# A change to a kernel

A Trainium2 kernel in raw Bass. Each change is traced through the code before it is run; then its result is given, and at the end why.

## The inputs

From the reference program:

~~~python
kernel_name = 'mk_gnn_ffn_d4_gnn_r32_0f6aa9'
~~~

The reference program's inputs, by name, type and shape:

~~~text
x: float32 [3125, 256]
src: int32 [53125]
dst: int32 [53125]
edge_attr_64: float32 [53125, 64]
edge_type_8: int32 [53125]
L0_gnn_g0: float32 [256]
L0_gnn_b0: float32 [256]
L0_gnn_W1a: float32 [256, 256]
L0_gnn_b1a: float32 [256]
L0_gnn_g1: float32 [256]
L0_gnn_bt1: float32 [256]
L0_gnn_W1b: float32 [256, 256]
L0_gnn_b1b: float32 [256]
L0_gnn_W2a: float32 [256, 256]
L0_gnn_b2a: float32 [256]
L0_gnn_g2: float32 [256]
L0_gnn_bt2: float32 [256]
L0_gnn_W2b: float32 [256, 256]
L0_gnn_b2b: float32 [256]
L0_ffn_W_fx: float32 [256, 512]
L0_ffn_b_fx: float32 [512]
L0_ffn_W_x: float32 [256, 512]
L0_ffn_b_x: float32 [512]
L0_ffn_W_slice: float32 [64, 64]
L0_ffn_b_slice: float32 [64]
L0_ffn_W_q: float32 [64, 64]
L0_ffn_W_k: float32 [64, 64]
L0_ffn_W_v: float32 [64, 64]
L0_ffn_W_out: float32 [512, 256]
L0_ffn_b_out: float32 [256]
L0_ffn_temperature: float32 [1, 8, 1, 1]
L1_gnn_W: float32 [256, 256]
L1_gnn_att_src: float32 [4, 64]
L1_gnn_att_dst: float32 [4, 64]
L1_gnn_bias: float32 [256]
L1_gnn_lin_w: float32 [256, 256]
L1_gnn_lin_b: float32 [256]
L1_ffn_Wr: float32 [256, 8]
L1_ffn_br: float32 [8]
L1_ffn_ln_g: float32 [8, 256]
L1_ffn_ln_b: float32 [8, 256]
L1_ffn_W1: float32 [8, 256, 1024]
L1_ffn_b1: float32 [8, 1024]
L1_ffn_W2: float32 [8, 1024, 256]
L1_ffn_b2: float32 [8, 256]
L2_gnn_W1: float32 [256, 576]
L2_gnn_b1: float32 [256]
L2_gnn_W2: float32 [256, 256]
L2_gnn_b2: float32 [256]
L2_gnn_W_ih: float32 [768, 256]
L2_gnn_b_ih: float32 [768]
L2_gnn_W_hh: float32 [768, 256]
L2_gnn_b_hh: float32 [768]
L2_ffn_router_w: float32 [32, 256]
L2_ffn_router_b: float32 [32]
L2_ffn_W1: float32 [32, 256, 64]
L2_ffn_b1: float32 [32, 64]
L2_ffn_W2: float32 [32, 64, 256]
L2_ffn_b2: float32 [32, 256]
L3_gnn_basis: float32 [4, 256, 256]
L3_gnn_w_comp: float32 [8, 4]
L3_gnn_bias: float32 [256]
L3_ffn_router_w1: float32 [256, 128]
L3_ffn_router_b1: float32 [128]
L3_ffn_router_w2: float32 [128, 6]
L3_ffn_router_b2: float32 [6]
L3_ffn_expert_w1: float32 [6, 256, 256]
L3_ffn_expert_b1: float32 [6, 256]
L3_ffn_expert_w2: float32 [6, 256, 256]
L3_ffn_expert_b2: float32 [6, 256]
L3_ffn_expert_w3: float32 [6, 256, 256]
L3_ffn_expert_b3: float32 [6, 256]
~~~

## The kernel

This version passes the check below. Parts that the changes do not touch are left out, as marked.

~~~python
from contextlib import ExitStack
import numpy as np
import concourse.bass as bass
from concourse import mybir
ALU = mybir.AluOpType
ACT = mybir.ActivationFunctionType
F32 = mybir.dt.float32
BF16 = mybir.dt.bfloat16
F16 = mybir.dt.float16
I32 = mybir.dt.int32
U32 = mybir.dt.uint32
AX = mybir.AxisListType.X
P = 128
D = 256
KD = D // P
N = 3125
NT = -(-N // P)
NP = NT * P
# ... lines 19 to 25 left out
U = 5
# ... lines 27 to 34 left out
ROWS = 8192
RING = 4
# ... lines 37 to 43 left out
    def __init__(self, eng, sem):
        self.eng, self.sem, self.base, self.k = eng, sem, 0, 0
    def at(self, base):
        self.base, self.k = base, 0
# ... lines 48 to 53 left out
    def __init__(self, nc):
        self.nc, self.ctx, self.handles = nc, ExitStack(), []
        Stage.number += 1
    def __enter__(self):
        return self
    def sem(self, name):
        self.handles.append(self.nc.alloc_semaphore(f"{name}_{Stage.number}"))
        return self.handles[-1]
    def sems(self, name, n):
        return [self.sem(f"{name}{i}") for i in range(n)]
    def block(self):
        return self.ctx.enter_context(self.nc.Block())
# ... lines 66 to 80 left out
def tile_at(buf, t, a=0, b=D):
    return buf[:, bass.ds(t, 1), a:b].rearrange("p o d -> p (o d)")
# ... lines 83 to 88 left out
    def __init__(self, nc, eng, tn):
        self.nc, self.eng, self.tn, self.tiles = nc, eng, tn, None
# ... lines 91 to 118 left out
def setup_memory(nc, ctx):
# ... lines 120 to 124 left out
    m.X = sb("residual", [P, NT, D])
    m.XN = sb("normed", [P, NT, D])
    m.XT = sb("normed_T", [P, KD, NP])
    m.BIG = sb("wide", [P, NT * AW + 2 * NT * D])
    m.AGG = view(m.BIG, 0, NT, AW)
    m.BB = view(m.BIG, NT * AW, 2 * NT * D)
    m.WS = sb("work", [P, 7168])
    m.PS = ctx.enter_context(nc.psum_tensor("ps", [P, 8, 512], F32))
# ... lines 133 to 136 left out
    m.before = sb("before", [P, P])
# ... lines 138 to 155 left out
    m.forth, m.back = sb("forth", [P, 2, NT], I32), sb("back", [P, 2, NT], I32)
# ... lines 157 to 169 left out
    m.rows_in = nc.dram_tensor("rows_in", (ROWS + 2 * P, D), F32).ap()
    m.rows_out = nc.dram_tensor("rows_out", (ROWS, D), F32).ap()
    m.table = nc.dram_tensor("table", (NP, D), F32).ap()
    m.table_gat = nc.dram_tensor("table_gat", (NP, D + 4), F32).ap()
    m.edge_rows = nc.dram_tensor("edge_rows", (P * WT, D + 4), F32).ap()
    m.table_rel = nc.dram_tensor("table_rel", (8 * NP, D), F32).ap()
# ... lines 176 to 179 left out
        block = st.block()
        @block.sync
        def _(sp):
            for k in range(3):
                sp.dma_start(m.keys[k], columns[k]).then_inc(m.keys_loaded, 16)
        @block.scalar
        def _(act):
            act.dma_start(m.X[:], x.rearrange("(t p) d -> p t d", p=P)).then_inc(m.x_loaded, 16)
# ... lines 188 to 251 left out
        block = st.block()
# ... lines 253 to 265 left out
        def _(pool):
            nc.gpsimd.memset(pick[0:2 * LOW].rearrange("p b t -> p (b t)"), 0.0).then_inc(initial, 1)
            nc.gpsimd.memset(parts[0:2 * LOW], 0.0).then_inc(initial, 1)
            nc.gpsimd.memset(ones[0:NT, :], 1.0).then_inc(initial, 1)
            nc.gpsimd.iota(slot, [[0, ET]], base=WT * P, channel_multiplier=1,
                           allow_small_or_imprecise_dtypes=True).then_inc(initial, 1)
        @block.scalar
        def _(act):
            act.wait_ge(initial, 4)
            nc.scalar.mul(pick[0:NT], m.ident[0:NT, 0:NT].unsqueeze(2).to_broadcast([NT, NT, P]), 256.0)
            low = slice(LOW, LOW + NT)
            nc.scalar.copy(pick[low], m.ident[low, low].unsqueeze(2).to_broadcast([NT, NT, P])).then_inc(picked, 1)
# ... lines 278 to 344 left out
def place_edges(nc, m, attr):
    HALF = NP // 2
    R = SG
    with Stage(nc) as st:
# ... lines 349 to 351 left out
        arrived, sent = st.sems("arrived", RING), st.sems("sent", RING)
        records = view(m.WS, 0, RING * SG, EA + 4)
        both = view(m.BB, 0, ET)
# ... lines 355 to 368 left out
        block = st.block()
        @block.scalar
        def _(act):
            act.wait_ge(edged, 1)
            for t in range(ET):
                if t >= R:
                    act.wait_ge(used, t - R + 1)
                nc.scalar.activation(wide[:, t % R, 0:WP], m.iotah[:, 0:WP], ACT.Sign, bias=edge[:, t:t + 1]
                                     ).then_inc(stepped, 1)
        @block.gpsimd
        def _(pool):
            pool.wait_ge(m.rec_blanked, 16 * -(-WP // (BLANK // 4)))
            pool.wait_ge(m.rows_blanked, 16 * ((ROWS + 2 * P) // (P * 6)))
            send_groups(nc, pool, m, records, range(PLACED), arrived, sent, filled)
        @block.sync
        def _(sp):
            for g in range(PLACED):
                if g >= RING:
                    sp.wait_ge(sent[g % RING], g // RING * 16 * SG)
                load_group(sp, attr, records, g, g % RING, arrived)
            for u in range(RING):
                sp.wait_ge(sent[u], len(range(u, PLACED, RING)) * 16 * SG)
# ... lines 391 to 436 left out
def load_group(sp, attr, records, g, u, arrived, size=SG):
    sp.dma_start(records[:, u * size:(u + 1) * size, 0:EA],
                 attr.rearrange("(t p) c -> p t c", p=P)[:, bass.ds(g * size, size), :]).then_inc(arrived[u], 16)
def send_groups(nc, pool, m, records, groups, arrived, sent, filled, size=SG, after=None):
    RING = len(sent)
    nc.gpsimd.memset(records[:, :, EA + 2:EA + 4], 0.0).then_inc(filled, 1)
    pool.wait_ge(filled, 1)
    for n, g in enumerate(groups):
# ... lines 445 to 453 left out
        for k in range(size):
            t = g * size + k
            nc.gpsimd.indirect_dma_start(m.rec2, bass.IndirectOffsetOnAxis(ap=m.record[:, t:t + 1], axis=0),
                                         records[:, u * size + k, :], None).then_inc(sent[u], 16)
        if after is not None:
            after(n)
def blank_records(nc, pool, m, buf, blanked, stored):
# ... lines 461 to 467 left out
    for n, w in enumerate(range(0, WP, BLANK)):
# ... lines 469 to 473 left out
def blank_rows(nc, pool, m, buf, blanked, stored):
    X = 6
    blank = view(buf, 0, X * D)
    nc.gpsimd.memset(blank, 0.0).then_inc(blanked, 1)
    pool.wait_ge(blanked, 1)
    r = m.rows_in.rearrange("(b p x) d -> b p (x d)", p=P, x=X)
# ... lines 480 to 489 stand in the diff
        came = st.sems("came", NT if picks else 0)
        stats, mv = view(m.WS, 0, NT, 6), view(m.WS, NT * 6, NT, 2)
# ... lines 492 to 498 stand in the diff
                for k in range(picks):
# ... lines 500 to 505 stand in the diff
            def results(t):
                dve.wait_ge(came[t], 16 * picks)
                at = src[:, t, :]
                if not shared:
                    v.tensor_tensor(at, at, got[0][:, t, :], ALU.add).then_inc(whole, 1)
                    return
                v.scalar_tensor_tensor(at, got[0][:, t, :], m.gate[:, t, 4:5], at, ALU.mult, ALU.add).then_inc(half, 1)
                dve.wait_ge(half, t + 1)
                v.scalar_tensor_tensor(at, got[1][:, t, :], m.gate[:, t, 5:6], at, ALU.mult, ALU.add
                                       ).then_inc(whole, 1)
            def moments(g):
                tiles = range(g * U, g * U + U)
                for t in tiles:
                    if picks:
                        results(t)
                        dve.wait_ge(whole, t + 1)
                    ins = v.bn_stats(stats[:, t, :], src[:, t, :])
                c.step(ins)
                for t in tiles:
                    ins = v.bn_aggr(mv[:, t, :], stats[:, t, :])
                c.step(ins)
                mine = slice(g * U, g * U + U)
                v.tensor_scalar(rstd[:, mine], mv[:, mine, 1], EPS, None, ALU.add).then_inc(vared, 1)
            def normal(g):
# ... lines 530 to 532 left out
                v.scalar_tensor_tensor(shift[:, mine], mv[:, mine, 0], -1.0, rstd[:, mine], ALU.mult, ALU.mult
                                       ).then_inc(shifted, 1)
                dve.wait_ge(shifted, g + 1)
                for t in range(g * U + BY_ACT, g * U + U):
                    v.tensor_scalar(dst[:, t, :], src[:, t, :], rstd[:, t:t + 1], shift[:, t:t + 1], ALU.mult, ALU.add
                                    ).then_inc(normed_v, 1)
            if ready is not None:
                dve.wait_ge(ready, 16)
            moments(0)
# ... lines 542 to 562 stand in the diff
                nc.scalar.activation(rstd[:, mine], rstd[:, mine], ACT.Sqrt).then_inc(rooted, 1)
                if g:
                    evict((g - 1) * U)
                    evict((g - 1) * U + 1)
                act.wait_ge(shifted, g + 1)
                for t in range(g * U, g * U + BY_ACT):
                    nc.scalar.activation(dst[:, t, :], src[:, t, :], ACT.Identity, bias=shift[:, t:t + 1],
                                         scale=rstd[:, t:t + 1]).then_inc(normed_a, 1)
                if g:
                    for n in range((g - 1) * U + 2, g * U):
# ... lines 573 to 592 stand in the diff
        ring = view(m.WS, 0, U, D)
        block = st.block()
        @block.scalar
        def _(act):
            for i in range(NT // U):
                for s in range(U):
                    t = i * U + s
                    act.wait_ge(turned, t + 1)
                    nc.scalar.copy(ring[:, s, :], tile_at(src, t)).then_inc(staged, 1)
# ... lines 602 to 614 left out
        def _(dve):
            dve.sem_inc(ps_used, U)
            for i in range(NT // U):
                for s in range(U):
                    t = i * U + s
                    dve.wait_ge(turned, t + 1 + U)
                    nc.vector.tensor_copy(dst[:, :, bass.ds(t * P, P)],
# ... lines 622 to 626 left out
def aggregate(nc, m, table, index):
    with Stage(nc) as st:
        hot, summed, added = (st.sem(s) for s in ("hot", "summed", "added"))
        R = 8
        RT = R * Q
        BEFORE = 2
        gathered = st.sems("gathered", RT)
        rows = view(m.BB, 0, RT, D)
        S = view(m.BB, RT * D, RT, P)
        block = st.block()
        @block.gpsimd
        def _(pool):
            for w in range(WT):
                if w >= RT:
                    pool.wait_ge(summed, w - RT + 1)
                nc.gpsimd.indirect_dma_start(rows[:, w % RT, :], None, table,
                                             bass.IndirectOffsetOnAxis(ap=index[:, w:w + 1], axis=0)
                                             ).then_inc(gathered[w % RT], 16)
# ... lines 645 to 682 left out
def linear_nodes(nc, m, srcT, weight, bias, width, finish, stores=None):
    BANKS = 8
    with Stage(nc) as st:
        loaded, made, biased, taken, stored = (st.sem(s) for s in ("loaded", "made", "biased", "taken", "stored"))
# ... lines 687 to 689 left out
        block = st.block()
        @block.sync
        def _(sp):
            sp.dma_start(w, weight.rearrange("(k p) n -> p k n", p=P)).then_inc(loaded, 16)
            if bias is not None:
                sp.dma_start(b, bias.unsqueeze(0).to_broadcast([P, width])).then_inc(loaded, 16)
            if stores is not None:
                sp.dma_start(m.table.rearrange("(t p) d -> p t d", p=P), stores[:]).then_inc(stored, 16)
                sp.wait_ge(stored, 16)
        @block.gpsimd
        def _(pool):
            if stores is not None:
                nc.gpsimd.memset(m.AGG[:], 0.0)
# ... lines 703 to 713 left out
        def _(dve):
            dve.wait_ge(loaded, 32 if bias is not None else 16)
            for t in range(NT):
                dve.wait_ge(made, t + 1)
                ps = m.PS[:, t % BANKS, 0:width]
                if bias is not None:
# ... lines 720 to 723 left out
                    ps = total[:, t % U, :]
                finish(t, ps).then_inc(taken, 1)
def batch_stats(nc, m, zT, gamma, beta):
    with Stage(nc) as st:
        loaded, dstep, vared, rooted = (st.sem(s) for s in ("loaded", "dstep", "vared", "rooted"))
        cuts = [(a, min(a + 512, N)) for a in range(0, N, 512)]
        stats = view(m.WS, 0, KD, 6 * len(cuts))
        mv = view(m.WS, 200, KD, 2)
        gb = view(m.WS, 210, 2, KD)
        std = view(m.WS, 220, KD)
        block = st.block()
        @block.sync
        def _(sp):
            sp.dma_start(gb[:, 0, :], gamma).then_inc(loaded, 16)
            sp.dma_start(gb[:, 1, :], beta).then_inc(loaded, 16)
# ... lines 739 to 756 left out
        def _(act):
            act.wait_ge(vared, 1)
            nc.scalar.activation(std, std, ACT.Sqrt).then_inc(rooted, 1)
def normalise_nodes(nc, m, zT, dst, table):
    with Stage(nc) as st:
        scaled, turned, taken, stored = (st.sem(s) for s in ("scaled", "turned", "taken", "stored"))
        ring = view(m.WS, 0, U, KD, P)
        rows = table.rearrange("(t p) d -> p t d", p=P)
        block = st.block()
        @block.sync
        def _(sp):
            for t in range(0, NT, U):
                sp.wait_ge(taken, t + U)
                sp.dma_start(rows[:, t:t + U, :], dst[:, t:t + U, :]).then_inc(stored, 16)
            sp.wait_ge(stored, 16 * (NT // U))
        @block.gpsimd
        def _(pool):
            for t in range(NT):
                pool.wait_ge(taken, t + 1)
                nc.gpsimd.tensor_copy(m.AGG[:, t, 0:D], dst[:, t, :])
# ... lines 777 to 795 left out
        def _(dve):
            for t in range(NT):
                dve.wait_ge(turned, t + 1)
                nc.vector.tensor_copy(dst[:, t, :], m.PS[:, t % U, 0:D]).then_inc(taken, 1)
def linear_features(nc, m, srcT, weight, bias, dstT, gamma, beta):
    BANKS = 8
    CHUNKS = NP // CH
    cuts = [(i * CH, min(i * CH + CH, N)) for i in range(CHUNKS) if i * CH < N]
    with Stage(nc) as st:
        loaded, made, taken, dstep, vared, rooted = (st.sem(s) for s in ("loaded", "made", "taken", "dstep", "vared",
# ... lines 806 to 809 left out
        mv = view(m.WS, 1200, KD, 2)
        gb = view(m.WS, 1210, 2, KD)
        std = view(m.WS, 1220, KD)
        block = st.block()
        @block.sync
        def _(sp):
            sp.dma_start(w, weight.rearrange("(k p) n -> p k n", p=P)).then_inc(loaded, 16)
            sp.dma_start(b, bias).then_inc(loaded, 16)
            sp.dma_start(gb[:, 0, :], gamma).then_inc(loaded, 16)
            sp.dma_start(gb[:, 1, :], beta).then_inc(loaded, 16)
# ... lines 820 to 860 left out
def gin_output(nc, m, zT, weight, bias, into_residual, table):
    with Stage(nc) as st:
        loaded, scaled, made, biased, taken, stored = (st.sem(s) for s in ("loaded", "scaled", "made", "biased", "taken",
# ... lines 864 to 868 left out
        block = st.block()
# ... lines 870 to 880 left out
        def _(pool):
            if table is not None:
                for t in range(NT):
                    pool.wait_ge(taken, t + 1)
                    nc.gpsimd.tensor_copy(m.AGG[:, t, 0:D], m.XN[:, t, :])
# ... lines 886 to 922 left out
    layernorm(nc, m, m.X, m.XN, m.XT, ready=m.x_loaded)
# ... lines 924 to 931 left out
def slice_attention(nc, m, a):
    H, C, QG = 8, 64, 64
# ... lines 934 to 959 left out
        zeroed, loaded, dstep, folded = (st.sem(s) for s in ("zeroed", "loaded", "dstep", "folded"))
        block = st.block()
        LOADS = 8 + 5
        @block.gpsimd
        def _(pool):
            for w in (w_sl, w_q, w_k, w_v):
                nc.gpsimd.memset(w, 0.0).then_inc(zeroed, 1)
# ... lines 967 to 1005 left out
        arrived, sent = st.sems("arrived", 2), st.sems("sent", 2)
# ... lines 1007 to 1018 left out
        block = st.block()
# ... lines 1020 to 1032 left out
        def _(pool):
            for s in range(U):
                ins = nc.gpsimd.memset(fx[:, s, :, FW - 1], 1.0)
            ins.then_inc(oned, 1)
            send_groups(nc, pool, m, records, range(PLACED, BESIDE), arrived, sent, filled)
        @block.scalar
        def _(act):
            def keep(t):
                act.wait_ge(weighted, t + 1)
                nc.scalar.copy(weights[:, t, :], sw[:, t % U, :]).then_inc(kept, 1)
# ... lines 1043 to 1132 left out
        dstep, zeroed, made, expd, copied = (st.sem(s) for s in ("dstep", "zeroed", "made", "expd", "copied"))
# ... lines 1134 to 1138 left out
        bank = [m.PS[:, b, :].rearrange("p (r f) -> p r f", r=PR) for b in range(8)]
        block = st.block()
        @block.gpsimd
        def _(pool):
            nc.gpsimd.memset(tok, 0.0).then_inc(zeroed, 1)
            nc.gpsimd.memset(att, 0.0).then_inc(zeroed, 1)
# ... lines 1145 to 1186 left out
        def _(act):
            act.wait_ge(copied, 4)
            for h in halves:
                nc.scalar.activation(att[h, :, h], att[h, :, h], ACT.Exp, scale=SCALE).then_inc(expd, 1)
# ... lines 1191 to 1222 left out
        staged, turned, copied, made, biased, taken = (st.sem(s) for s in names)
        filled = st.sem("filled")
        arrived, sent = st.sems("arrived", 2), st.sems("sent", 2)
# ... lines 1226 to 1229 left out
        block = st.block()
# ... lines 1231 to 1239 left out
        def _(pool):
            send_groups(nc, pool, m, records, range(BESIDE, EARLY), arrived, sent, filled)
# ... lines 1242 to 1290 left out
def graph_attention(nc, m, a):
    H, C = 4, 64
    RW = D + H
# ... lines 1294 to 1298 left out
    with Stage(nc) as st:
        (loaded, made, copied, weighed, scored, rowed) = (
            st.sem(s) for s in ("loaded", "made", "copied", "weighed", "scored", "rowed"))
        stored = st.sems("stored", U)
        BANKS = 8
# ... lines 1304 to 1309 left out
        block = st.block()
# ... lines 1311 to 1323 left out
        def _(act):
            for t in range(NT):
                act.wait_ge(made, t + 1)
                if t >= U:
                    act.wait_ge(stored[t % U], t // U * 16)
                nc.scalar.copy(row[:, t % U, 0:D], m.PS[:, t % BANKS, 0:D]).then_inc(copied, 1)
# ... lines 1330 to 1340 left out
        def _(pool):
            for t in range(NT):
                pool.wait_ge(scored, t + 1)
                nc.gpsimd.tensor_copy(row[:, t % U, D:RW], scores[:, t, 0:H]).then_inc(rowed, 1)
# ... lines 1345 to 1364 left out
    with Stage(nc) as st:
        names = ("hot", "masked", "made", "topped", "bested", "initial")
        hot, masked, made, topped, bested, initial = (st.sem(s) for s in names)
        R, RS, RR = 8, 4, 6
        gathered, stored = st.sems("gathered", RR * Q), st.sems("stored", RR)
        S = view(m.WS, 0, RS * Q, P)
# ... lines 1371 to 1374 left out
        rows = view(m.AF, 0, RR * Q, RW)
        diag = high[:, 0:RS * Q * H * P].rearrange("p (u h e) -> p u h e", u=RS * Q, h=H)
        MASK = float(2.0 ** 100)
        block = st.block()
# ... lines 1379 to 1466 left out
    with Stage(nc) as st:
# ... lines 1468 to 1471 left out
        R, RT = 8, 4
        came = st.sems("came", R)
        S = view(m.WS, 0, R * Q, P)
# ... lines 1475 to 1478 left out
        rows = view(high, 0, R * Q, RW)
        block = st.block()
# ... lines 1481 to 1542 left out
        def _(dve):
# ... lines 1544 to 1591 left out
            mixed = [f for n in range(4) for f in ((0, add(n)), (2, exponents(n)))]
            written_out(R, (4, hots), *mixed)
    with Stage(nc) as st:
        loaded, dstep = st.sem("loaded"), st.sem("dstep")
        bias = m.WS[:, 0:D]
        rd = view(m.WS, D, NT, H)
        block = st.block()
        @block.sync
        def _(sp):
            sp.dma_start(bias, a["L1_gnn_bias"].unsqueeze(0).to_broadcast([P, D])).then_inc(loaded, 16)
# ... lines 1602 to 1618 left out
def route(nc, m, ne, picks, size, tiles, keep=False):
# ... lines 1620 to 1633 left out
        total, before, first, count = (take(ne) for _ in range(4))
# ... lines 1635 to 1642 left out
        block = st.block()
        if keep:
            @block.sync
            def _(sp):
                sp.dma_start(m.table.rearrange("(t p) d -> p t d", p=P), m.XN[:]).then_inc(m.kept, 16)
        @block.gpsimd
        def _(pool):
            nc.gpsimd.memset(ones, 1.0).then_inc(filled, 1)
            nc.gpsimd.iota(trash, [[P, picks], [0, NT]], base=tiles * size, channel_multiplier=1,
                           allow_small_or_imprecise_dtypes=True).then_inc(filled, 1)
        @block.tensor
        def _(pe):
            pe.wait_ge(hot, 1)
            for k, (a, b) in enumerate(chunks):
                nc.tensor.matmul(m.PS[:, 2 * k, 0:(b - a) * C], m.onesb[:], oh[:, a * C:b * C], start=True, stop=True)
                nc.tensor.matmul(m.PS[:, 2 * k + 1, 0:(b - a) * C], m.notafterb[:], oh[:, a * C:b * C], start=True,
                                 stop=True).then_inc(summed, 1)
# ... lines 1660 to 1699 left out
def list_rows(nc, m, picks, columns):
    C = picks * NT
    CHUNKS = 5
    with Stage(nc) as st:
        names = ("numbered", "dstep", "high", "low", "scaled", "listed", "passed")
        numbered, dstep, high, low, scaled, listed, passed = (st.sem(s) for s in names)
        spare = m.XT[:].rearrange("p k n -> p (k n)")
# ... lines 1707 to 1713 left out
        block = st.block()
        @block.gpsimd
        def _(pool):
            nc.gpsimd.iota(number, [[0, 1]], base=0, channel_multiplier=1, allow_small_or_imprecise_dtypes=True
                           ).then_inc(numbered, 1)
# ... lines 1719 to 1751 left out
def send_rows(nc, m, picks, beside=None):
    with Stage(nc) as st:
        sent, loaded = st.sem("sent"), st.sem("loaded")
        block = st.block()
        if beside is not None:
            @block.sync
            def _(sp):
                sp.wait_ge(loaded, 16 * beside(sp, loaded))
        @block.gpsimd
        def _(pool):
            for k in range(picks):
                for t in range(NT):
# ... lines 1764 to 1769 stand in the diff
        XTf = m.XT[:].rearrange("p k n -> p (k n)")
        got = [m.XN, XTf.rearrange("p (t d) -> p t d", d=D)]
        rows = out.rearrange("(t p) d -> p t d", p=P)
        block = st.block()
        @block.gpsimd
        def _(pool):
            for t in range(NT):
                for k in range(picks):
                    nc.gpsimd.indirect_dma_start(got[k][:, t, :], None, m.results,
                                                 bass.IndirectOffsetOnAxis(ap=m.back[:, k, t:t + 1], axis=0)
                                                 ).then_inc(came[t], 16)
        @block.vector
        def _(dve):
            v = nc.vector
            for t in range(NT):
                dve.wait_ge(came[t], 16 * picks)
                at = m.X[:, t, :]
                v.scalar_tensor_tensor(at, got[0][:, t, :], m.gate[:, t, 4:5], at, ALU.mult, ALU.add).then_inc(half, 1)
                dve.wait_ge(half, t + 1)
# ... lines 1789 to 1791 left out
        def _(sp):
            for t in range(0, NT, U):
                sp.wait_ge(whole, t + U)
                sp.dma_start(rows[:, t:t + U, :], m.X[:, t:t + U, :]).then_inc(stored, 16)
            sp.wait_ge(stored, 16 * (NT // U))
def expert_pair(nc, m, a):
    NE, HD = 8, 1024
    KH = HD // P
# ... lines 1800 to 1809 left out
    route(nc, m, NE, 2, P, W, keep=True)
    list_rows(nc, m, 2, W)
    with Stage(nc) as st:
        names = ("turned", "shaped", "made", "active", "done", "ready", "smalls")
        turned, shaped, made, active, done, ready, smalls = (st.sem(s) for s in names)
        R = RING
        filled = st.sem("filled")
        arrived, sent = st.sems("arrived", R), st.sems("sent", R)
        came, came1, stored = (st.sems(s, R) for s in ("came", "came1", "stored"))
        records = view(m.BIG, NE * KH * D, R * HALF, EA + 4)
        normed = m.XN[:].rearrange("p t d -> p (t d)")
        spare = m.XT[:].rearrange("p k n -> p (k n)")
        w1 = [view(normed, q * KD * HD, KD, HD) for q in range(R - 1)] + [view(spare, 0, KD, HD)]
# ... lines 1823 to 1825 left out
        b1 = view(m.WS, 32, NE, KH)
# ... lines 1827 to 1830 left out
        block = st.block()
# ... lines 1832 to 1943 left out
def gates(nc, m, weight, bias, ne, softmax_first, hidden=None, routed=False, beside=None):
    srcT = m.XT if hidden is None else hidden
    KX = 1 if hidden is not None else KD
    with Stage(nc) as st:
        names = ("loaded", "made", "shown", "turned", "dstep", "differed", "expd", "passed", "vared", "rooted", "shifted")
        loaded, made, shown, turned, dstep, differed, expd, passed, vared, rooted, shifted = (st.sem(s) for s in names)
        again = hidden is None
        BY_ACT = 14
        stats, mv = view(m.WS, 6400, NT, 6), view(m.WS, 6560, NT, 2)
# ... lines 1953 to 1961 left out
        block = st.block()
        @block.sync
        def _(sp):
            sp.dma_start(w, weight.rearrange("(k p) n -> p k n", p=P)).then_inc(loaded, 16)
            sp.dma_start(b, bias.unsqueeze(1)).then_inc(loaded, 16)
            if beside is not None:
                beside(sp)
# ... lines 1969 to 1984 left out
        def _(pe):
            make_logits(nc, pe, m, srcT, KX, w, flat, ne, W, loaded, made, shown, turned)
        @block.gpsimd
        def _(pool):
            if again:
                pool.wait_ge(shifted, 1)
                for t in range(BY_ACT, NT):
                    nc.gpsimd.tensor_scalar(m.XN[:, t, :], m.XN[:, t, :], rstd[:, t:t + 1], shift[:, t:t + 1],
                                            ALU.mult, ALU.add)
        @block.vector
        def _(dve):
# ... lines 1996 to 2037 left out
                v.tensor_copy(m.gate[:, :, 4:6], two)
                return
            experts = m.iota[:, 0:W].unsqueeze(1).to_broadcast([P, NT, W])
            for k, at in ((0, hit), (1, hit2)):
# ... lines 2042 to 2056 stand in the diff
                 "added")
        loaded, oned, indexed, hot, turned, tcopied, made, mixed, active, summed, added = (
            st.sem(s) for s in names)
        R, RS = 8, 4
        gathered, came = st.sems("gathered", RS * Q), st.sems("came", R)
        rows = view(m.WS, 0, RS * Q, CW)
# ... lines 2063 to 2067 left out
        S = view(m.BB, 0, RS * Q, P)
        ST = view(m.BB, RS * Q * P, RS * Q, P)
        attT = view(m.BB, 2 * RS * Q * P, RS * Q, P)
        o += R * Q + D
        Sb = m.WS[:, o:o + 2 * Q * P // 2].bitcast(BF16).rearrange("p (s e) -> p s e", e=P)
        block = st.block()
        @block.sync
        def _(sp):
            sp.dma_start(wa[0:EA, :], w1[2 * D:2 * D + EA, :]).then_inc(loaded, 16)
            r = m.rec2.rearrange("(p w) c -> p w c", p=P)
            def records(j, u, i):
                sp.wait_ge(summed, (j + 1) * Q)
                sp.dma_start(rec[:, u * Q:(u + 1) * Q, :], r[:, bass.ds(j * Q, Q), :]).then_inc(came[u], 16)
# ... lines 2081 to 2182 left out
        loaded = st.sem("loaded")
        block = st.block()
        @block.sync
        def _(sp):
            sp.dma_start(b2, a["L2_gnn_b2"].unsqueeze(0).to_broadcast([P, D])).then_inc(loaded, 16)
            sp.wait_ge(loaded, 16)
# ... lines 2189 to 2193 left out
    with Stage(nc) as st:
        names = ("loaded", "dstep", "made", "biased", "gated", "tanhed", "reset", "inner", "used")
        loaded, dstep, made, biased, gated, tanhed, reset, inner, used = (st.sem(s) for s in names)
# ... lines 2197 to 2204 left out
        block = st.block()
        @block.sync
        def _(sp):
            sp.dma_start(wi, a["L2_gnn_W_ih"].rearrange("(k p) n -> p k n", p=P)).then_inc(loaded, 16)
            sp.dma_start(wh, a["L2_gnn_W_hh"].rearrange("(k p) n -> p k n", p=P)).then_inc(loaded, 16)
            sp.dma_start(bi, a["L2_gnn_b_ih"].unsqueeze(0).to_broadcast([P, D3])).then_inc(loaded, 16)
            sp.dma_start(bh, a["L2_gnn_b_hh"].unsqueeze(0).to_broadcast([P, D3])).then_inc(loaded, 16)
# ... lines 2212 to 2221 left out
        def _(pe):
            te = nc.tensor
            pe.wait_ge(loaded, 64)
            for t in range(NT):
                if t >= 4:
                    pe.wait_ge(used, t - 3)
                b0, b1 = m.PS[:, t % 4, :], m.PS[:, 4 + t % 4, :]
# ... lines 2229 to 2238 left out
        def _(dve):
# ... lines 2240 to 2242 left out
            def biases(t, s):
                dve.wait_ge(made, t + 1)
                b1 = m.PS[:, 4 + t % 4, :]
# ... lines 2246 to 2268 left out
def one_expert(nc, m, a):
    NE, HD = 32, 64
    W = (N + NE * (P - 1)) // P
    layernorm(nc, m, m.X, m.XN, m.XT)
    with Stage(nc) as st:
        names = ("loaded", "made", "shown", "turned", "dstep", "passed")
        loaded, made, shown, turned, dstep, passed = (st.sem(s) for s in names)
# ... lines 2276 to 2283 left out
        block = st.block()
        @block.sync
        def _(sp):
            sp.dma_start(wr, a["L2_ffn_router_w"].rearrange("(k p) n -> p k n", p=P)).then_inc(loaded, 16)
            sp.dma_start(br, a["L2_ffn_router_b"].unsqueeze(1)).then_inc(loaded, 16)
        @block.scalar
        def _(act):
            show_logits(nc, act, m, flat, br, NE, loaded, made, shown)
        @block.tensor
        def _(pe):
            make_logits(nc, pe, m, m.XT, KD, wr, flat, NE, NE, loaded, made, shown, turned)
# ... lines 2295 to 2311 left out
    w1 = view(m.BB, 0, NE, KD, HD)
    w2 = m.BB[0:HY, NE * KD * HD:NE * (KD * HD + D)].rearrange("p (e d) -> p e d", d=D)
    b1 = m.WS[0:HD, 0:NE]
    halves = m.WS[0:HD, NE:2 * NE].rearrange("p (s k) -> p s k", s=2)
    def weights_in(sp, loaded):
        w1d = a["L2_ffn_W1"].rearrange("e (k p) h -> k p e h", p=P)
        for k in range(KD):
            sp.dma_start(w1[:, :, k, :], w1d[k]).then_inc(loaded, 16)
        sp.dma_start(w2[0:HD], a["L2_ffn_W2"].rearrange("e h d -> h e d")).then_inc(loaded, 16)
        sp.dma_start(w2[HD:HY], a["L2_ffn_b2"].unsqueeze(0)).then_inc(loaded, 16)
# ... lines 2322 to 2328 stand in the diff
        R = 8
        WARM = 48
        came, stored = st.sems("came", R), st.sems("stored", R)
        o = 2 * NE
        w1s = [view(m.WS, o + q * KD * HD, KD, HD) for q in range(2)]
# ... lines 2334 to 2341 left out
        rin = m.rows_in[0:W * P].rearrange("(w p) d -> w p d", p=P)
        m.results = m.rows_out[0:W * P]
        rout = m.results.rearrange("(w p) d -> w p d", p=P)
        block = st.block()
        @block.sync
        def _(sp):
            def load(d, u, r):
                sp.wait_ge(turned, d + 1)
                sp.dma_start(xs[u], rin[bass.ds(d, 1)].rearrange("o p d -> (o p) d")).then_inc(came[u], 16)
            def store(d, u, r):
                sp.wait_ge(ready, d + 3)
                sp.dma_start(rout[bass.ds(d, 1)].rearrange("o p d -> (o p) d"), ys[u % 4]).then_inc(stored[u], 16)
# ... lines 2354 to 2397 left out
        def _(act):
            def relu(d, u, r):
# ... lines 2400 to 2402 left out
                nc.scalar.activation(hT[u % 2][0:HD], m.PS[0:HD, 2 + u % 2, 0:P], ACT.Relu,
                                     bias=b1[:, bass.ds(e, 1)]).then_inc(active, 1)
            act.sem_inc(active, 2)
            nc.scalar.copy(b1.rearrange("p (k s) -> p s k", s=2), halves).then_inc(biased, 1)
# ... lines 2407 to 2409 left out
        def _(dve):
# ... lines 2411 to 2415 left out
            def finish(d, u, r):
                dve.wait_ge(done, d + 3)
                dve.wait_ge(stored[(u + 4) % R], 16 * r + 16)
                v.tensor_scalar(ys[u % 4], m.PS[:, 4 + u % 2, 0:D], 0.0, None, ALU.max).then_inc(ready, 1)
            for q in range(2):
                v.memset(hT[q][HD:HY], 1.0).then_inc(oned, 1)
            dve.sem_inc(shaped, 2)
            dve.sem_inc(ready, 2)
            for u in range(4, R):
# ... lines 2425 to 2480 stand in the diff
        def _(sp):
            to = m.table_rel.rearrange("(r t p) d -> p t r d", p=P, t=NT)
            for i in range(NT // U):
                for s in range(U):
                    t = i * U + s
                    sp.wait_ge(taken_a, 2 * t + 4)
                    sp.wait_ge(taken_v, 2 * t + 4)
                    sp.dma_start(to[:, bass.ds(t, 1), :, :].rearrange("p o r d -> p (o r) d"),
                                 outs[s].rearrange("p (r d) -> p r d", r=NR)).then_inc(stored[s], 16)
# ... lines 2490 to 2492 left out
        def _(pe):
            pe.sem_inc(made, 2 * U)
            for i in range(NT // U):
                for s in range(U):
                    t = i * U + s
                    pe.wait_ge(staged, t + 1)
                    for half, sem in ((0, taken_a), (1, taken_v)):
                        pe.wait_ge(sem, 2 * t + 2)
                        for q in range(QB // 2 * half, QB // 2 * (half + 1)):
# ... lines 2502 to 2531 left out
        block = st.block()
        @block.vector
        def _(dve):
            nc.vector.memset(m.AGG[:], 0.0)
    aggregate(nc, m, m.table_rel, m.rel1)
    with Stage(nc) as st:
        loaded, dstep = st.sem("loaded"), st.sem("dstep")
        bias = m.WS[:, 0:D]
        block = st.block()
        @block.sync
        def _(sp):
            sp.dma_start(bias, a["L3_gnn_bias"].unsqueeze(0).to_broadcast([P, D])).then_inc(loaded, 16)
        @block.vector
        def _(dve):
            c = Chain(dve, dstep)
            dve.wait_ge(loaded, 16)
            c.step(nc.vector.tensor_tensor(m.XN[:], m.AGG[:, :, 0:D], bias.unsqueeze(1).to_broadcast([P, NT, D]),
                                           ALU.add))
            c.step(nc.vector.scalar_tensor_tensor(m.X[:], m.XN[:], 0.0, m.X[:], ALU.max, ALU.add))
def deep_experts(nc, m, a, out):
    NE, HR = 6, 128
    layernorm(nc, m, m.X, m.XN, m.XT)
    routed = view(m.BB, 0, 1, NP)
    with Stage(nc) as st:
        loaded, made, taken = (st.sem(s) for s in ("loaded", "made", "taken"))
        w = view(m.WS, 0, KD, HR)
        b = view(m.WS, KD * HR, 1)
        block = st.block()
        @block.sync
        def _(sp):
            sp.dma_start(w, a["L3_ffn_router_w1"].rearrange("(k p) n -> p k n", p=P)).then_inc(loaded, 16)
            sp.dma_start(b, a["L3_ffn_router_b1"]).then_inc(loaded, 16)
# ... lines 2564 to 2587 left out
    with Stage(nc) as st:
        names = ("turned", "shaped", "made1", "active1", "made2", "active2", "done", "ready", "smalls")
        turned, shaped, made1, active1, made2, active2, done, ready, smalls = (st.sem(s) for s in names)
# ... lines 2591 to 2593 left out
        camex, came1, came2, came3, stored = (st.sems(s, R) for s in ("camex", "came1", "came2", "came3", "stored"))
# ... lines 2595 to 2597 left out
        b1, b2 = view(m.AF, 0, NE, KD), view(m.AF, 16, NE, KD)
# ... lines 2599 to 2605 left out
        block = st.block()
# ... lines 2607 to 2761 left out
    def pad(a, rows, fill=0):
# ... lines 2763 to 2786 left out
~~~

## The check

Each version is built for the chip and then run in the instruction-level simulator with its race detector on. The run must end, and the outputs must be finite and agree with the reference within bounds. A version can fail by a data race, a semaphore race, a deadlock, NaN or inf, wrong values, a read of memory that it has not written, or a refusal by the build. The simulator fills memory that was never written with NaN and refuses most reads of bytes that still belong to an earlier tile. The race detector takes semaphore waits and drains, with what follows from them, as order. Queue order serves between TensorE's matmuls and transposes, except in the row-tile case below; on another engine it does not order a compute instruction's write after an earlier compute instruction's read, whatever the distance. It also counts as data races, when nothing orders them, two engines on one PSUM bank and 32-partition quadrant, reads included; two matmuls from different row tiles of one tiling mode into one bank and quadrant; and two Pool instructions in which different Q7 cores both read or both write the same 16 partitions, the cores being counted from each operand's start partition. A wait on an engine's compute instruction covers its earlier compute instructions. Most reads of SBUF or PSUM bytes last written under another tensor's name are refused, padding included.

## Change 1, to the kernel above

~~~diff
--- before.py
+++ after.py
@@ -480,10 +480,12 @@
     for b in range((ROWS + 2 * P) // (P * X)):
         pool.dma_start(r[b], blank).then_inc(stored, 16)
     pool.wait_ge(stored, 16 * ((ROWS + 2 * P) // (P * X)))
-def layernorm(nc, m, src, dst, dstT, picks=0, shared=True, ready=None):
+def layernorm(nc, m, src, dst, dstT, picks=0, shared=True, ready=None, product=None):
     GROUPS = NT // U
     BY_ACT = 2
-    LAST_BY_DVE = 2
+    LAST_BY_DVE = 0 if product else 2
+    RT = 4 if product else 8
+    LAG, BEHIND = 2, 3
     with Stage(nc) as st:
         names = ("dstep", "half", "whole", "vared", "rooted", "shifted", "normed_v", "normed_a", "turned", "evicted")
         (dstep, half, whole, vared, rooted, shifted, normed_v, normed_a, turned, evicted) = (st.sem(s) for s in names)
@@ -492,7 +494,14 @@
         rstd, shift = (view(m.WS, NT * 8 + k * 32, 32)[:, 0:NT] for k in range(2))
         got = [dst, view(m.BB, 0, NT, D)]
         order = [g * U + s for g in range(GROUPS) for s in (*range(BY_ACT, U), *range(BY_ACT))]
-        block = st.block()
+        if product:
+            product.prepare(st, evicted)
+        block = st.block()
+        if product:
+            @block.sync
+            def _(sp):
+                product.loads(sp)
+                product.stores(sp)
         @block.gpsimd
         def _(pool):
             for t in range(NT):
@@ -500,6 +509,8 @@
                     nc.gpsimd.indirect_dma_start(got[k][:, t, :], None, m.results,
                                                  bass.IndirectOffsetOnAxis(ap=m.back[:, k, t:t + 1], axis=0)
                                                  ).then_inc(came[t], 16)
+            if product:
+                product.aside(pool)
         @block.vector
         def _(dve):
             v, c = nc.vector, Chain(dve, dstep)
@@ -542,21 +553,29 @@
             for g in range(GROUPS):
                 if picks:
                     normal(g)
+                if product:
+                    for n in range(max(g * U - BEHIND - U + 1, 0), g * U - BEHIND + 1):
+                        product.by_dve(dve, n, order[n])
                 if g + 1 < GROUPS:
                     moments(g + 1)
                 if not picks:
                     normal(g)
+            if product:
+                for n in range((GROUPS - 1) * U - BEHIND + 1, NT):
+                    product.by_dve(dve, n, order[n])
             for n in range(NT - LAST_BY_DVE, NT):
                 t = order[n]
                 dve.wait_ge(turned, n + 1)
-                v.tensor_copy(dstT[:, :, t * P:(t + 1) * P], m.PS[:, n % 8, 0:D].rearrange("p (k n) -> p k n", k=KD))
+                v.tensor_copy(dstT[:, :, t * P:(t + 1) * P], m.PS[:, n % RT, 0:D].rearrange("p (k n) -> p k n", k=KD))
         @block.scalar
         def _(act):
             def evict(n):
                 t = order[n]
                 act.wait_ge(turned, n + 1)
-                nc.scalar.copy(dstT[:, :, t * P:(t + 1) * P], m.PS[:, n % 8, 0:D].rearrange("p (k n) -> p k n", k=KD)
+                nc.scalar.copy(dstT[:, :, t * P:(t + 1) * P], m.PS[:, n % RT, 0:D].rearrange("p (k n) -> p k n", k=KD)
                                ).then_inc(evicted, 1)
+                if product and n >= BEHIND:
+                    product.by_act(act, n - BEHIND, order[n - BEHIND])
             for g in range(GROUPS):
                 mine = slice(g * U, g * U + U)
                 act.wait_ge(vared, g + 1)
@@ -573,20 +592,30 @@
                         evict(n)
             for n in range(NT - U, NT - LAST_BY_DVE):
                 evict(n)
+            if product:
+                for n in range(NT - BEHIND, NT):
+                    product.by_act(act, n, order[n])
         @block.tensor
         def _(pe):
+            if product:
+                product.begin(pe)
             for n, t in enumerate(order):
                 g, s = divmod(t, U)
                 if s < BY_ACT:
                     pe.wait_ge(normed_a, g * BY_ACT + s + 1)
                 else:
                     pe.wait_ge(normed_v, g * (U - BY_ACT) + s - BY_ACT + 1)
-                if n >= 8:
-                    pe.wait_ge(evicted, n - 7)
+                if n >= RT:
+                    pe.wait_ge(evicted, n - RT + 1)
                 for k in range(KD):
-                    mm = nc.tensor.transpose(m.PS[:, n % 8, k * P:(k + 1) * P], dst[:, t, k * P:(k + 1) * P],
+                    mm = nc.tensor.transpose(m.PS[:, n % RT, k * P:(k + 1) * P], dst[:, t, k * P:(k + 1) * P],
                                              m.ident[:])
                 mm.then_inc(turned, 1)
+                if product and n >= LAG:
+                    product.multiply(pe, n - LAG, order[n - LAG])
+            if product:
+                for n in range(NT - LAG, NT):
+                    product.multiply(pe, n, order[n])
 def turn(nc, m, src, dst):
     with Stage(nc) as st:
         staged, turned, ps_used = (st.sem(s) for s in ("staged", "turned", "ps_used"))
@@ -1764,6 +1793,56 @@
                     nc.gpsimd.indirect_dma_start(m.rows_in, bass.IndirectOffsetOnAxis(ap=m.forth[:, k, t:t + 1], axis=0),
                                                  m.XN[:, t, :], None).then_inc(sent, 16)
             pool.wait_ge(sent, 16 * picks * NT)
+def send_and_mix(nc, m, a, beside):
+    NR, NB, IL = 8, 4, 16
+    w = view(m.AF, 0, KD * NR * D).rearrange("p (k r d) -> p k r d", k=KD, r=NR)
+    mixer = m.AF[0:IL * NB, KD * NR * D:KD * NR * D + P]
+    comp = m.AF[0:IL * NB, KD * NR * D + P:KD * NR * D + P + NR]
+    spare = m.XT[:].rearrange("p k n -> p (k n)")
+    basis = spare[0:IL * NB, 0:NR * KD * D].rearrange("p (q d) -> p q d", d=D)
+    with Stage(nc) as st:
+        sent, came, loaded, masked, mixed, made, taken = (
+            st.sem(s) for s in ("sent", "came", "loaded", "masked", "mixed", "made", "taken"))
+        block = st.block()
+        @block.sync
+        def _(sp):
+            for i in range(IL):
+                sp.dma_start(comp[i * NB:(i + 1) * NB, :], a["L3_gnn_w_comp"]).then_inc(loaded, 16)
+            sp.dma_start(basis, a["L3_gnn_basis"].rearrange("b i d -> (b i) d").rearrange("(q p) d -> p q d", p=IL * NB)
+                         ).then_inc(loaded, 16)
+            sp.wait_ge(came, 16 * beside(sp, came))
+        @block.gpsimd
+        def _(pool):
+            g = nc.gpsimd
+            mv = mixer.rearrange("p (i r) -> p i r", r=NR)
+            g.memset(mixer, 1.0).then_inc(masked, 1)
+            pool.wait_ge(masked, 1)
+            g.affine_select(out=mv, in_=mv, compare_op=ALU.is_ge, fill=0.0, base=0, pattern=[[-NB, IL], [0, NR]],
+                            channel_multiplier=1).then_inc(masked, 1)
+            pool.wait_ge(masked, 2)
+            g.affine_select(out=mv, in_=mv, compare_op=ALU.is_ge, fill=0.0, base=NB - 1,
+                            pattern=[[NB, IL], [0, NR]], channel_multiplier=-1).then_inc(masked, 1)
+            for t in range(NT):
+                g.indirect_dma_start(m.rows_in, bass.IndirectOffsetOnAxis(ap=m.forth[:, 0, t:t + 1], axis=0),
+                                     m.XN[:, t, :], None).then_inc(sent, 16)
+            pool.wait_ge(sent, 16 * NT)
+        @block.vector
+        def _(dve):
+            dve.wait_ge(masked, 3)
+            dve.wait_ge(loaded, 16 * (IL + 1))
+            mv = mixer.rearrange("p (i r) -> p i r", r=NR)
+            nc.vector.tensor_tensor(mv, mv, comp.unsqueeze(1).to_broadcast([IL * NB, IL, NR]), ALU.mult
+                                    ).then_inc(mixed, 1)
+            for q in range(NR * KD):
+                dve.wait_ge(made, q + 1)
+                nc.vector.tensor_copy(w[:, q % KD, q // KD, :], m.PS[:, q % 4, 0:D]).then_inc(taken, 1)
+        @block.tensor
+        def _(pe):
+            pe.wait_ge(mixed, 1)
+            for q in range(NR * KD):
+                if q >= 4:
+                    pe.wait_ge(taken, q - 3)
+                nc.tensor.matmul(m.PS[:, q % 4, 0:D], mixer, basis[:, q, :], start=True, stop=True).then_inc(made, 1)
 def fetch_rows(nc, m, picks, out):
     with Stage(nc) as st:
         came, half, whole, stored = st.sems("came", NT), st.sem("half"), st.sem("whole"), st.sem("stored")
@@ -2042,15 +2121,53 @@
                 c.step(v.tensor_tensor(at, experts, whichf[:, :, k:k + 1].to_broadcast([P, NT, W]), ALU.is_equal))
                 c.step(v.tensor_tensor(at, at, two[:, :, k:k + 1].to_broadcast([P, NT, W]), ALU.mult))
             v.tensor_tensor(m.gate[:], hit, hit2, ALU.add)
+class BothEnds:
+    def __init__(self, nc, m, w1, b1, by_dst, by_src):
+        self.nc, self.m, self.w1, self.b1, self.by_dst, self.by_src = nc, m, w1, b1, by_dst, by_src
+        self.w = view(m.WS, 512, KD, 2 * D)
+        self.b = m.WS[:, 512 + KD * 2 * D:512 + KD * 2 * D + D]
+    def prepare(self, st, evicted):
+        self.evicted = evicted
+        self.loaded, self.made, self.taken_a, self.taken_v, self.stored = (
+            st.sem(s) for s in ("w_loaded", "w_made", "taken_a", "taken_v", "stored"))
+    def loads(self, sp):
+        for k, rows in enumerate((self.w1[D:2 * D, :], self.w1[0:D, :])):
+            sp.dma_start(self.w[:, :, k * D:(k + 1) * D], rows.rearrange("(k p) n -> p k n", p=P)
+                         ).then_inc(self.loaded, 16)
+        sp.dma_start(self.b, self.b1.unsqueeze(0).to_broadcast([P, D])).then_inc(self.loaded, 16)
+    def stores(self, sp):
+        to = self.m.table.rearrange("(t p) d -> p t d", p=P)
+        for g in range(0, NT, U):
+            sp.wait_ge(self.taken_a, g + U)
+            sp.dma_start(to[:, g:g + U, :], self.by_dst[:, g:g + U, :]).then_inc(self.stored, 16)
+        sp.wait_ge(self.stored, 16 * (NT // U))
+    def aside(self, pool):
+        self.nc.gpsimd.memset(self.m.AGG[:], 0.0)
+    def begin(self, pe):
+        pe.wait_ge(self.loaded, 48)
+    def multiply(self, pe, n, t):
+        pe.wait_ge(self.evicted, n + 1)
+        if n >= 4:
+            pe.wait_ge(self.taken_a, n - 3)
+            pe.wait_ge(self.taken_v, n - 3)
+        for k in range(KD):
+            mm = self.nc.tensor.matmul(self.m.PS[:, 4 + n % 4, :], self.m.XT[:, k, t * P:(t + 1) * P],
+                                       self.w[:, k, :], start=(k == 0), stop=(k == KD - 1))
+        mm.then_inc(self.made, 1)
+    def by_act(self, act, n, t):
+        act.wait_ge(self.made, n + 1)
+        self.nc.scalar.copy(self.by_dst[:, t, :], self.m.PS[:, 4 + n % 4, 0:D]).then_inc(self.taken_a, 1)
+    def by_dve(self, dve, n, t):
+        if n == 0:
+            dve.wait_ge(self.loaded, 48)
+        dve.wait_ge(self.made, n + 1)
+        self.nc.vector.tensor_tensor(self.by_src[:, t, :], self.m.PS[:, 4 + n % 4, D:2 * D], self.b, ALU.add
+                                     ).then_inc(self.taken_v, 1)
 def edge_update(nc, m, a):
-    layernorm(nc, m, m.X, m.XN, m.XT, picks=2)
     w1 = a["L2_gnn_W1"]
     by_dst = view(m.BB, 0, NT, D)
     by_src = view(m.BB, NT * D, NT, D)
-    def keep(dst):
-        return lambda t, ps: nc.vector.tensor_copy(tile_at(dst, t), ps)
-    linear_nodes(nc, m, m.XT, w1[D:2 * D, :], None, D, keep(by_dst))
-    linear_nodes(nc, m, m.XT, w1[0:D, :], a["L2_gnn_b1"], D, keep(by_src), stores=by_dst)
+    layernorm(nc, m, m.X, m.XN, m.XT, picks=2, product=BothEnds(nc, m, w1, a["L2_gnn_b1"], by_dst, by_src))
     CW = D + 1
     with Stage(nc) as st:
         names = ("loaded", "oned", "indexed", "hot", "turned", "tcopied", "made", "mixed", "active", "summed",
@@ -2322,7 +2439,7 @@
         for s in range(2):
             sp.dma_start(halves[:, s, :], a["L2_ffn_b1"][s * HD:(s + 1) * HD, :]).then_inc(loaded, 16)
         return KD + 4
-    send_rows(nc, m, 1, weights_in)
+    send_and_mix(nc, m, a, weights_in)
     with Stage(nc) as st:
         names = ("turned", "shaped", "copied", "made", "active", "done", "ready", "oned", "biased")
         turned, shaped, copied, made, active, done, ready, oned, biased = (st.sem(s) for s in names)
@@ -2425,56 +2542,15 @@
                 dve.sem_inc(stored[u], 16)
             pipeline(dve, R, (2, shape), (0, finish), total=W)
 def relations(nc, m, a):
-    NR, NB = 8, 4
+    NR = 8
     layernorm(nc, m, m.X, m.XN, m.XT, picks=1, shared=False)
-    IL = 16
-    w = m.BB[:, 0:KD * NR * D].rearrange("p (k r d) -> p k r d", k=KD, r=NR)
-    mixer = m.AF[0:IL * NB, 0:P]
-    comp = m.AF[0:IL * NB, P:P + NR]
-    basis = m.AF[0:IL * NB, 256:256 + NR * KD * D].rearrange("p (q d) -> p q d", d=D)
-    with Stage(nc) as st:
-        loaded, masked, mixed, made, taken = (st.sem(s) for s in ("loaded", "masked", "mixed", "made", "taken"))
-        block = st.block()
-        @block.sync
-        def _(sp):
-            for i in range(IL):
-                sp.dma_start(comp[i * NB:(i + 1) * NB, :], a["L3_gnn_w_comp"]).then_inc(loaded, 16)
-            sp.dma_start(basis, a["L3_gnn_basis"].rearrange("b i d -> (b i) d").rearrange("(q p) d -> p q d", p=IL * NB)
-                         ).then_inc(loaded, 16)
-        @block.gpsimd
-        def _(pool):
-            g = nc.gpsimd
-            mv = mixer.rearrange("p (i r) -> p i r", r=NR)
-            g.memset(mixer, 1.0).then_inc(masked, 1)
-            pool.wait_ge(masked, 1)
-            g.affine_select(out=mv, in_=mv, compare_op=ALU.is_ge, fill=0.0, base=0, pattern=[[-NB, IL], [0, NR]],
-                            channel_multiplier=1).then_inc(masked, 1)
-            pool.wait_ge(masked, 2)
-            g.affine_select(out=mv, in_=mv, compare_op=ALU.is_ge, fill=0.0, base=NB - 1,
-                            pattern=[[NB, IL], [0, NR]], channel_multiplier=-1).then_inc(masked, 1)
-        @block.vector
-        def _(dve):
-            dve.wait_ge(masked, 3)
-            dve.wait_ge(loaded, 16 * (IL + 1))
-            mv = mixer.rearrange("p (i r) -> p i r", r=NR)
-            nc.vector.tensor_tensor(mv, mv, comp.unsqueeze(1).to_broadcast([IL * NB, IL, NR]), ALU.mult
-                                    ).then_inc(mixed, 1)
-            for q in range(NR * KD):
-                dve.wait_ge(made, q + 1)
-                nc.vector.tensor_copy(w[:, q % KD, q // KD, :], m.PS[:, q % 4, 0:D]).then_inc(taken, 1)
-        @block.tensor
-        def _(pe):
-            pe.wait_ge(mixed, 1)
-            for q in range(NR * KD):
-                if q >= 4:
-                    pe.wait_ge(taken, q - 3)
-                nc.tensor.matmul(m.PS[:, q % 4, 0:D], mixer, basis[:, q, :], start=True, stop=True).then_inc(made, 1)
+    w = view(m.AF, 0, KD * NR * D).rearrange("p (k r d) -> p k r d", k=KD, r=NR)
     with Stage(nc) as st:
         staged, made, taken_a, taken_v = (st.sem(s) for s in ("staged", "made", "taken_a", "taken_v"))
         stored = st.sems("stored", U)
         ring = view(m.WS, 0, U, KD, P)
         RO = NR * D
-        outs = [view(m.BB, KD * RO + s * RO, RO) if s < 4 else view(m.AF, 0, RO) for s in range(U)]
+        outs = [view(m.BB, s * RO, RO) for s in range(U)]
         block = st.block()
         QB = RO // 512
         @block.sync
~~~

### Trace

1. The diff by hunk.
 - `layernorm` gains `product`, with `LAST_BY_DVE = 0`, `RT = 4`, `LAG, BEHIND = 2, 3`.
 - `product.prepare` adds semaphores. A sync body runs `loads` and `stores`; the gpsimd body adds `aside`.
 - The vector body adds `by_dve`, `evict` adds `by_act`, and the tensor body adds `begin` and `multiply`. Transposes move from `n % 8` to `n % RT`.
 - `send_and_mix` is new: `w`, `mixer` and `comp` in `m.AF`, `basis` in `m.XT`, PSUM banks 0 to 3.
 - `BothEnds` is new: weights in `m.WS`, PSUM banks 4 to 7, outputs `by_dst` and `by_src` in `m.BB`. It replaces two `linear_nodes` calls in `edge_update`.
 - `one_expert` calls `send_and_mix`. `relations` drops the mixing stage, reads `w` in `m.AF` and puts all `outs` in `m.BB`.

2. Sizes. NT = 25, U = 5, GROUPS = 5, KD = 2. `stats` takes WS 0..150, `mv` 150..200, `rstd` 200..232, `shift` 232..264. `self.w` takes 512..1536 and `self.b` 1536..1792. Nothing overlaps, and 1792 is below 7168.

3. Tile order. `order` begins 2, 3, 4, 0, 1, 7, 8, 9, 5, 6. Each block of five positions is one group of tiles. `stores` waits `taken_a >= g + U`; at g = 0 that is 5, hence tiles 0 to 4, and at g = 20 it is 25. The final wait is 16 * 5 = 80. The store counts agree.

4. Does `by_dst` overwrite a gathered row still wanted? `got[1]` is `view(m.BB, 0, NT, D)`, the same bytes as `by_dst`. `by_act` for tile t waits `made`, which follows the transpose of t, which follows its normalisation, which follows `results(t)` and its wait on `came[t]`. Gathers for other tiles land in other rows. This overlay is ordered.

5. Do the transpose banks hold? Transpose n writes bank n % 4. For n = 4, `pe.wait_ge(evicted, 1)` covers evict(0); for n = 12 the wait is 9; for n = 24 it is 21. With `LAST_BY_DVE = 0` all 25 evictions come from ACT, in order 0 to 24, so the count names the position.

6. Does `multiply` wait for its inputs? It waits `evicted >= n + 1`, so `XT` of its tile is written, and `begin` waits 48, all three loads. The output is 512 fp32 columns, exactly one bank. Bank 4 + n % 4 is reused at n = 4 after `taken_a >= 1` and `taken_v >= 1`; at n = 24 after 21 and 21. PE writes against both readers are ordered.

7. Can the three queues lock up? PE issues T5, M3, T6, M4, T7, M5 and so on.
 - DVE at g = 1 runs `by_dve` for n = 0, 1, 2 (range(max(-2, 0), 3)). M2 needs `evicted >= 3`; ACT runs evict(2) in its g = 1 pass after `shifted >= 2`, which DVE raised in `normal(1)`.
 - DVE at g = 2 runs n = 3..7. M7 needs `evicted >= 8`, given by ACT after `shifted >= 3`, and `taken_a >= 4`, given by by_act(3) at evict(6). M7 also needs `taken_v >= 4`, from by_dve(3), earlier in the same loop.
 - ACT at g = 2 reaches by_act(6), which needs M6 and so `taken_v >= 3`, already raised at g = 1. At g = 3, by_act(8) needs `taken_v >= 5`, raised at g = 2.
 - The tail runs by_dve 18..24, multiply 23 and 24, by_act 22..24. No cycle appears.

8. Who reads a product bank, and when? ACT runs `act.wait_ge(self.made, n + 1)` and then copies `self.m.PS[:, 4 + n % 4, 0:D]`. DVE runs `dve.wait_ge(self.made, n + 1)` and then reads `self.m.PS[:, 4 + n % 4, D:2 * D]`. For n = 0 both read bank 4 on partitions 0 to 127, columns 0..255 and 256..511. The columns are disjoint, the bank and all four quadrants are the same. The Trainium skill's PSUM page says two engines on one bank and quadrant collide, ScalarE read against VectorE read included, even at disjoint columns. The check counts reads too. Is there another order between the two?

9. Search for that order at n = 0. DVE: `normal(1)` (waits on `shifted`), then by_dve(0), by_dve(1), by_dve(2), then `moments(2)`. ACT: wait `shifted >= 2`, two activations, evict(2), evict(3), by_act(0). by_act(0) additionally has `turned >= 4` behind it, which is PE work not depending on `taken_v`. ACT's next wait on DVE is `vared >= 3`, after by_act(0). DVE's path to by_dve(0) holds only `made >= 1` and earlier events; its waits on ACT through the square root come before ACT's evict(2). Neither read waits for the other.

10. Middle trip, n = 12, bank 4. by_act(12) comes with evict(15) at ACT's g = 4, which first waits `vared >= 5`. DVE's g = 3 range is 8..12, before `moments(4)`, so here by_dve(12) is ordered first. For n = 13, bank 5: by_act(13) comes with evict(16), while DVE takes n = 13 after `normal(4)`; that read is not behind `vared >= 5`. M13 gives `made`, and only M17 asks for both `taken` counts. Unordered again. The last, n = 24, bank 4, is released to both by `made >= 25`, with nothing after it to order them. So the overlap exists at several positions.

11. The rest, briefly. `send_and_mix`: matmul q waits `taken >= q - 3`, the mixer waits chain 1, 2, 3, and `loaded` 16 * 17 = 272 counts 16 + 1 loads. `basis` takes 4096 of 6400 XT words. `outs` ends at 5 * 2048 = 10240, within 12800. Whether `one_expert` touches AF between is in left-out lines. All of that runs after `edge_update`.

12. Weighing. The first and best-supported fault is the shared product bank: ACT and DVE both released by `made`, reading one bank and quadrant set with no edge between them. The pair is unordered on every schedule at n = 0, and it is met in the layer-2 layernorm before the new mixing stage. The forecast is a data race reported as a PSUM bank conflict.

Verdict before the run: it fails with a data race (chance of passing: 4 in 100).

### Result

The version failed with a data race.

~~~text
PsumBankConflict: PSUM bank conflict (core 0): Activation READ(ps) and the earlier DVE READ(ps) both use PSUM bank 4, partitions 0-31, and nothing orders them: the earlier instruction is DVE instruction #5108 and engine Activation is only synchronized with DVE instructions through #5104.
Prior Instruction I-59464 : DVE TensorTensor wait:S[w_made_33]>=1 out=[dt.float32@wide_set+13512:[[19400, 128], [1, 256]]] in=[dt.float32@ps_set+2304:[[4096, 128], [1, 256]], dt.float32@work_set+1536:[[7168, 128], [1, 256]]] op=AluOpType.add  update:S[taken_v_33]++1
Current Instruction I-59672 : ACT TensorCopy wait:S[w_made_33]>=1 out=[dt.float32@wide_set+7112:[[19400, 128], [1, 256]]] in=[dt.float32@ps_set+2048:[[4096, 128], [1, 256]]]  update:S[taken_a_33]++1
~~~

## Trying a fix

Steps 8 to 10 found it: DVE I-59464 reads `ps_set+2304`, ACT I-59672 `ps_set+2048`, both bank 4, released only by `w_made_33`. The repair can order each pair. Making `by_act` wait on `taken_v` fits; the reverse wait would stop `by_dve(2)` before `moments(2)`, which ACT needs first.

~~~diff
--- before.py
+++ after.py
@@ -2157,4 +2157,5 @@
     def by_act(self, act, n, t):
         act.wait_ge(self.made, n + 1)
+        act.wait_ge(self.taken_v, n + 1)
         self.nc.scalar.copy(self.by_dst[:, t, :], self.m.PS[:, 4 + n % 4, 0:D]).then_inc(self.taken_a, 1)
     def by_dve(self, dve, n, t):
~~~

Each ACT read now follows the DVE read of the same product, and `multiply` already orders bank reuse. The new risk is a deadlock. `by_act(3)` precedes ACT's wait for `shifted >= 3`, but `by_dve(3)` needs only `normal(2)`, whose root ACT has already issued, and M3. Evict(n) precedes `by_act(n - 3)`, so M(n) stays reachable through the tail. The remaining doubt is a hidden fault in the new mixing stage, where left-out lines decide the use of `m.AF`. Chance of passing: 85 in 100.

The patched version passed the check.

The run confirms that ordering each pair of product reads is enough and that no deadlock follows in the simulator; the patched version was not run on a chip. The patch cures the fault. It gives up the overlap of the ACT and DVE reads of one product, while reads of different products in different banks may still overlap. The pass met no fault in the mixing stage, but no run tested that hunk alone.

## Why change 1 failed

The deciding rule is in the check's text and in the Trainium skill's PSUM page: two engines on one bank and 32-partition quadrant conflict, two reads and disjoint columns included. Before the change, the printed evacuation in `linear_nodes` ran on DVE alone, one call for each half of the product. On trn2 the page measured the PSUM collision error and wrong read data for overlapping ScalarE and VectorE reads, so a run on a chip could end with that error and wrong values when the reads overlap.

The trace in hindsight. The forecast was right, and by the real cause. Steps 8 and 9 decide it, and they hold. Step 10's split also recounts: `by_dve(12)` comes before `moments(4)` raises `vared` to 5, whereas `by_dve(13)` comes after it. The failing run confirms the race at n = 0; n = 13 and n = 24 are supported by the code only. In step 11 the use of `m.AF` in `one_expert` rested on left-out lines. The passing run of the patched version met no fault there in the simulator.

To carry over. When one matmul result is divided by columns between ScalarE and VectorE, both parts lie in one bank and the same quadrants, so check that the two evacuations are ordered with each other; a shared completion semaphore releases both at once. Accesses by two engines may go unordered only if they use different banks or different quadrants.
